# A change to a kernel

A Trainium2 kernel in raw Bass. Each change is traced through the code before it is run; then its result is given, and at the end why.

## The inputs

From the reference program:

~~~python
kernel_name = 'mk_perceiver_d2_seqx_r8_4d8f72'
~~~

The reference program's inputs, by name, type and shape:

~~~text
x: float32 [32, 64, 128]
ctx_1024: float32 [32, 128, 128]
mask_Bx1xSxS2_ik1: int32 [32, 1, 64, 128]
L0_xattn_WQ: float32 [128, 1024]
L0_xattn_WK: float32 [128, 1024]
L0_xattn_WV: float32 [128, 1024]
L0_xattn_WO: float32 [1024, 128]
L0_xattn_bO: float32 [128]
L0_attn_scale1: float32 [128]
L0_attn_scale2: float32 [128]
L0_attn_gamma: float32 [128]
L0_attn_qkv_w: float32 [384, 128]
L0_attn_proj_w: float32 [128, 128]
L0_attn_proj_b: float32 [128]
L0_attn_conv1_w: float32 [256, 128]
L0_attn_conv1_b: float32 [256]
L0_attn_conv2_w: float32 [128, 256]
L0_attn_conv2_b: float32 [128]
L0_ffn_router_w: float32 [128, 4]
L0_ffn_router_b: float32 [4]
L0_ffn_wq: float32 [4, 128, 128]
L0_ffn_bq: float32 [4, 128]
L0_ffn_wk: float32 [4, 128, 128]
L0_ffn_bk: float32 [4, 128]
L0_ffn_wv: float32 [4, 128, 128]
L0_ffn_bv: float32 [4, 128]
L0_ffn_wo: float32 [4, 128, 128]
L0_ffn_bo: float32 [4, 128]
L1_xattn_W_out: float32 [128, 128]
L1_xattn_b_out: float32 [128]
L1_attn_Wq: float32 [128, 128]
L1_attn_bq: float32 [128]
L1_attn_Wk: float32 [128, 128]
L1_attn_bk: float32 [128]
L1_attn_Wv: float32 [128, 128]
L1_attn_bv: float32 [128]
L1_attn_Wo: float32 [128, 128]
L1_attn_bo: float32 [128]
L1_attn_rel_emb: float32 [511, 8]
L1_ffn_ln1_weight: float32 [128]
L1_ffn_ln1_bias: float32 [128]
L1_ffn_ln2_weight: float32 [128]
L1_ffn_ln2_bias: float32 [128]
L1_ffn_qkv_weight: float32 [256, 128]
L1_ffn_proj_weight: float32 [128, 128]
L1_ffn_router_weight: float32 [128, 8]
L1_ffn_moe_w1: float32 [8, 128, 512]
L1_ffn_moe_w2: float32 [8, 512, 128]
~~~

## The kernel

This version passes the check below. Parts that the changes do not touch are left out, as marked.

~~~python
from contextlib import ExitStack
import concourse.bass as bass
from concourse import mybir
from concourse.alu_op_type import AluOpType as ALU
ACT = mybir.ActivationFunctionType
AX = mybir.AxisListType
F32 = mybir.dt.float32
BF16 = mybir.dt.bfloat16
I32 = mybir.dt.int32
U32 = mybir.dt.uint32
B, S, D = 32, 64, 128
KEYS = 128
HEADS = 16
HD = D // HEADS
DK = 64
P = 128
TILES = B * S // P
TB = P // S
PAIRS = HEADS // 2
UCOL = 1024
LN_EPS = 1e-5
RMS_NUM = float(D) ** 0.5 + 1e-6
E0 = 4
E1, TOPK, FFN = 8, 2, 512
# ... lines 25 to 27 left out
ROW7 = D + 2 * (E1 - DENSE)
S5, B5 = B, S
# ... lines 30 to 36 stand in the diff
        ("wq", 512), ("wk", 512), ("wv", 512), ("wo", 512), ("bq", 4), ("bk", 4),
        ("W_outT", 128), ("WqT", 128), ("WkT", 128), ("WvT", 128), ("WoT", 128), ("bq1", 1), ("bk1", 1),
        ("relT", 128), ("q5T", 128), ("k5T", 128), ("v5T", 128), ("proj5T", 128), ("rw5", 8)]
EARLY = 128 + 4 * 1024
OFF, _at = {}, 0
for _n, _w in PACK:
    OFF[_n] = (_at, _w)
    _at += _w
WCOLS = _at
# ... lines 46 to 66 left out
def run_units(eng, units, tiles, step, tail=3, peel=2):
# ... lines 68 to 77 left out
def wait(eng, sem, value):
    if isinstance(value, int):
        if value <= 0:
            return
    else:
        assert value.min_val > 0, "a wait in a loop has to be on a count above zero"
    eng.wait_ge(sem, value)
class Chain:
    def __init__(self, sem):
        self.sem, self.n = sem, 0
    def link(self, eng, ins):
        ins.then_inc(self.sem, 1)
        self.n += 1
        eng.wait_ge(self.sem, self.n)
def bc(ap, shape):
    return ap.broadcast_to(shape)
def build(nc, A, out):
    es = ExitStack()
    with es:
        def sb(name, shape, dt=F32):
            return es.enter_context(nc.sbuf_tensor(name, shape, dt))
        held = []
        def sems(st, prefix, names):
            got = {x: nc.alloc_semaphore(prefix + x) for x in names.split()}
            held.extend(got.values())
            return got
# ... lines 104 to 107 left out
        W = sb("W", [P, WCOLS])
        R = sb("R", [P, RCOLS])
        X = sb("X", [P, TILES, D])
        XnT = sb("XnT", [D, TILES * P])
        nhalf = sb("nhalf", [P, TILES])
# ... lines 113 to 115 left out
        def w(name, lo=0, n=None):
            o, width = OFF[name]
            return W[:, o + lo:o + (lo + n if n is not None else width)]
        def row(name, lo=0, n=None):
            o, width = ROFF[name]
            return R[:, o + lo:o + (lo + n if n is not None else width)]
        ident = w("ident")
        ps4 = es.enter_context(nc.psum_tensor("scores", [P, 4, 512], F32))
        psS = [ps4[:, 2 * i:2 * i + 2, :].rearrange("p b c -> p (b c)") for i in range(2)]
        psT = es.enter_context(nc.psum_tensor("probsT", [P, UCOL], F32))
        psO = es.enter_context(nc.psum_tensor("mixed", [P, 512], F32))
        psM = es.enter_context(nc.psum_tensor("misc", [P, 512], F32))
        def dram(name, shape, dt=F32):
            return nc.dram_tensor(name, shape, dt, kind="Internal").ap()
        shared = dict(nc=nc, A=A, out=out, es=es, early=early, sb=sb, sems=sems, W=W, R=R, X=X, XnT=XnT, ctx=ctx, ctxT=ctxT, nhalf=nhalf, w=w, row=row,
                     ident=ident, ps4=ps4, psS=psS, psT=psT, psO=psO, psM=psM, dram=dram)
        K = type("K", (), shared)
# ... lines 133 to 142 left out
    K.load = K.sems(K.es, "load_", "x weights ctxT ctx rows rest const")
def norm_stats(dve, stats, st6, mv, src, groups, var_ready):
    for t in range(TILES):
        last = dve.bn_stats(st6[:, t, :], src[:, t, :])
    last.then_inc(stats, 1)
    dve.wait_ge(stats, 1)
    for t in range(TILES):
        last = dve.bn_aggr(mv[:, t, :], st6[:, t, :])
        if (t + 1) % (TILES // groups) == 0:
            last.then_inc(var_ready, 1)
def layer_norm(K, tag, router=None, keep=None, src=None, affine=None):
    nc = K.nc
    G = 4
    groups = TILES // G
    src = K.X if src is None else src
    with ExitStack() as st:
        s = K.sems(st, tag, "stats scaled var vareps rstd normed turned copied logits logitsout xT")
        sb = lambda n, sh: st.enter_context(nc.sbuf_tensor(tag + n, sh, F32))
        st6, mv, rstd = sb("st6", [P, TILES, 6]), sb("mv", [P, TILES, 2]), sb("rstd", [P, TILES])
        xn = sb("xn", [P, TILES, D]) if keep is None else keep
        xT = sb("xT", [P, 2, G * P])
        with nc.Block() as block:
            @block.vector
            def _(dve):
                def logits(g):
# ... lines 168 to 171 left out
                for g in range(groups):
# ... lines 173 to 176 left out
                    if affine is not None:
                        rows = xn[:, g * G:(g + 1) * G, :]
# ... lines 179 to 203 left out
            def _(act):
                for g in range(groups):
                    act.wait_ge(s["turned"], g + 1)
                    if router is not None:
                        wait(act, s["logits"], g - 1)
                        act.copy(xT[:, g % 2, :], K.psS[g % 2][:, 0:G * P]).then_inc(s["xT"], 1)
                    act.copy(K.XnT[:, g * G * P:(g + 1) * G * P], K.psS[g % 2][:, 0:G * P]).then_inc(s["copied"], 1)
            @block.gpsimd
            def _(pool):
                for g in range(groups):
                    tiles = slice(g * G, (g + 1) * G)
                    pool.wait_ge(s["var"], g + 1)
                    pool.tensor_scalar(rstd[:, tiles], mv[:, tiles, 1], LN_EPS, None, ALU.add).then_inc(s["vareps"], 1)
                    pool.wait_ge(s["vareps"], g + 1)
                    pool.tensor_tensor(rstd[:, tiles], rstd[:, tiles], K.nhalf[:, tiles], ALU.pow).then_inc(s["rstd"], 1)
UNIT_SEMS = "scored maxed shifted exped turned tcopied mixed recip normed "
class Attention:
    def __init__(self, K, st, s, tag, total, keys, scale, cols=UCOL):
        self.K, self.s, self.total, self.keys, self.scale, self.cols = K, s, total, keys, scale, cols
        self.groups = cols // keys
        nc = K.nc
        self.P = st.enter_context(nc.sbuf_tensor(tag + "P", [P, 2, cols], F32))
        self.PT = st.enter_context(nc.sbuf_tensor(tag + "PT", [P, 2, cols], F32))
        self.mx = st.enter_context(nc.sbuf_tensor(tag + "mx", [P, 2, self.groups], F32))
# ... lines 228 to 236 left out
        mx = self.mx[:, a.up, :]
# ... lines 238 to 249 left out
        dve.tensor_tensor(pr, sc, top, ALU.subtract).then_inc(s["shifted"], 1)
# ... lines 251 to 277 left out
    G = 4
    groups = TILES // G
    with ExitStack() as st:
        s = K.sems(st, "n1_", "stats var vareps rstd normed turned copied pre preout")
        sb = lambda n, sh: st.enter_context(nc.sbuf_tensor("n1_" + n, sh, F32))
        st6, mv, rstd = sb("st6", [P, TILES, 6]), sb("mv", [P, TILES, 2]), sb("rstd", [P, TILES])
        xn = sb("xn", [P, TILES, D])
# ... lines 285 to 289 left out
            def _(sp):
                sp.dma_start(K.X[:, :, :], K.A["x"].rearrange("t p d -> p t d")).then_inc(ld["x"], 16)
                sp.dma_start(K.W[:, 0:P], K.A["wpack"][:, 0:P]).then_inc(ld["x"], 16)
                sp.dma_start(K.W[:, P:EARLY], K.A["wpack"][:, P:EARLY]).then_inc(ld["weights"], 16)
                sp.dma_start(K.ctxT[:, :, :], K.A["ctxT"].rearrange("b d k -> d b k")).then_inc(ld["ctxT"], 16)
                sp.dma_start(K.ctx[:, :, :], K.A["ctx"].rearrange("b k d -> k b d")).then_inc(ld["ctx"], 16)
            @block.vector
            def _(dve):
                dve.wait_ge(ld["x"], 32)
                norm_stats(dve, s["stats"], st6, mv, K.X, groups, s["var"])
                for g in range(groups):
                    dve.wait_ge(s["rstd"], g + 1)
                    for t in range(g * G, (g + 1) * G):
                        last = dve.tensor_scalar(xn[:, t, :], K.X[:, t, :], mv[:, t, 0:1], rstd[:, t:t + 1],
                                                 ALU.subtract, ALU.mult)
                    last.then_inc(s["normed"], 1)
            @block.gpsimd
            def _(pool):
                pool.memset(K.nhalf[:, :], -0.5).then_inc(ld["const"], 1)
                pool.wait_ge(ld["const"], 1)
                for g in range(groups):
                    tiles = slice(g * G, (g + 1) * G)
                    pool.wait_ge(s["var"], g + 1)
                    pool.tensor_scalar(rstd[:, tiles], mv[:, tiles, 1], LN_EPS, None, ALU.add).then_inc(s["vareps"], 1)
                    pool.wait_ge(s["vareps"], g + 1)
                    pool.tensor_tensor(rstd[:, tiles], rstd[:, tiles], K.nhalf[:, tiles], ALU.pow).then_inc(s["rstd"], 1)
# ... lines 316 to 340 left out
            def _(act):
                def turned(g):
                    act.wait_ge(s["turned"], g + 1)
                    act.copy(K.XnT[:, g * G * P:(g + 1) * G * P], K.psS[g % 2][:, 0:G * P]).then_inc(s["copied"], 1)
                for g in range(groups):
                    turned(g)
                    for i in (2 * g, 2 * g + 1):
                        _, _, dst, r, hh = products[i]
                        act.wait_ge(s["pre"], i + 1)
                        act.copy(dst[:, bass.ds(8 * r + hh, 4, 2), :],
                                 psW[i % 2].rearrange("p (c d) -> p c d", c=4)).then_inc(s["preout"], 1)
def stage_cross_wide(K):
    nc, w = K.nc, K.w
    with ExitStack() as st:
        s = K.sems(st, "c1_", UNIT_SEMS + "chain cin gt gtout read rtout scaled y yout xin")
        sb = lambda n, sh, dt=F32: st.enter_context(nc.sbuf_tensor("c1_" + n, sh, dt))
# ... lines 357 to 359 left out
        xs = sb("xs", [P, 2, P])
        GT = sb("GT", [P, 2, TB, HEADS, S])
# ... lines 362 to 366 left out
        at = Attention(K, st, s, "c1_", TOTAL, KEYS, 1.0 / DK ** 0.5)
        M = K.psM
        at.reader = "read", 2
# ... lines 370 to 372 left out
            def _(sp):
                sp.dma_start(K.R[:, :], K.A["rpack"].partition_broadcast(P)).then_inc(K.load["rows"], 16)
                sp.dma_start(K.W[:, EARLY:], K.A["wpack"][:, EARLY:]).then_inc(K.load["rest"], 16)
                sp.wait_ge(K.load["rest"], 16)
# ... lines 377 to 526 left out
def stage_linear(K):
    nc, w, row = K.nc, K.w, K.row
    G, GROUPS = 2, TILES // 2
    N = G * P
    K.Xmid = K.early.enter_context(nc.sbuf_tensor("Xmid", [P, TILES, D], F32))
# ... lines 532 to 534 left out
        sb = lambda n, sh, dt=F32: st.enter_context(nc.sbuf_tensor("l2_" + n, sh, dt))
        Wqkv = sb("Wqkv", [D, 3 * D])
        st6, mv = sb("st6", [P, 2, G, 6]), sb("mv", [P, 2, G, 2])
        rs = sb("rs", [P, 2, 2, G])
        xn = sb("xn", [P, 2, G, D])
# ... lines 540 to 590 left out
                            last = dve.tensor_scalar(KV[:, a.par, i, b, D:], w("headmask"),
                                                     ps[:, TB * D + b:TB * D + b + 1], None, ALU.mult)
# ... lines 593 to 768 left out
def stage_mlp(K):
    nc, w, row = K.nc, K.w, K.row
    G, GROUPS = 2, TILES // 2
    N = G * P
    with ExitStack() as st:
        s = K.sems(st, "m2_", "weights ss scaled rs xn turned xnT h gelu y ya yg ym")
        sb = lambda n, sh, dt=F32: st.enter_context(nc.sbuf_tensor("m2_" + n, sh, dt))
        W1 = sb("W1", [D, 2 * D])
        sq, ss, rs = sb("sq", [P, 2, G, D]), sb("ss", [P, 2, G]), sb("rs", [P, 2, G])
        xn, xnT, hT = sb("xn", [P, 2, G, D]), sb("xnT", [D, 2, N]), sb("hT", [P, 2, 2, N])
# ... lines 779 to 782 left out
        with nc.Block() as block:
# ... lines 784 to 868 left out
            def _(pe):
                def turn(a):
                    if not inside(a):
                        return
                    pe.wait_ge(s["xn"], a.n + 1)
# ... lines 874 to 902 left out
def rank_columns(dve, ch, rank, less, l, E):
    ch.link(dve, dve.memset(less[:, :, :, :], 0.0))
    shape = [P, TILES, E]
    for e in range(E):
        le = l[:, :, e:e + 1]
        if e + 1 < E:
            last = dve.tensor_tensor(less[:, :, e + 1:, e], l[:, :, e + 1:], bc(le, [P, TILES, E - e - 1]), ALU.is_le)
        if e:
            last = dve.tensor_tensor(less[:, :, 0:e, e], l[:, :, 0:e], bc(le, [P, TILES, e]), ALU.is_lt)
    ch.link(dve, last)
    ch.link(dve, dve.tensor_reduce(rank, less[:, :, :, :], AX.X, ALU.add))
def stage_expert_attention(K):
    nc, w, row = K.nc, K.w, K.row
    K.late = K.sems(K.es, "late_", "context")
# ... lines 917 to 995 stand in the diff
            U, TOTAL, TILE_S = E0, TILES * E0, 1
            QT, Ks = sb("QT", [P, 2, E0, P]), sb("Ks", [P, 2, E0, P])
            RK = sb("RK", [P, 2, TB, 4, S])
            Pr, PT = sb("P", [P, 2, UCOL]), sb("PT", [P, 2, UCOL])
            mx = sb("mx", [P, 2, HEADS])
            rl, o = sb("rl", [P, 2, PAIRS, 2]), sb("o", [P, 2, E0, D])
            oT, ya = sb("oT", [D, E0, P]), sb("ya", [P, D])
            boe, wb, yb = sb("boe", [P, E0, D]), sb("wb", [P, E0, D]), sb("yb", [P, 2, D])
# ... lines 1004 to 1009 stand in the diff
                        if n >= TOTAL:
                            return
                        t, e = divmod(n, U)
                        pool.wait_ge(s["kout"], t + 1)
                        wait(pool, s["scored"], TILE_S * (n - 1))
                        pool.tensor_tensor(RK[:, n % 2, :, :, :],
                                           bc(Ks[:, t % 2, e, :].rearrange("p (b k) -> p b k", b=TB).unsqueeze(2), [P, TB, 4, S]),
                                           bc(w("quadmask").unsqueeze(1).unsqueeze(3), [P, TB, 4, S]), ALU.mult).then_inc(
                                               s["kbd"], 1)
                    def weigh(t):
                        pool.wait_ge(s["normed"], U * (t + 1))
                        ob = o[:, t % 2, :, :]
                        pool.tensor_tensor(ob, ob, bc(wtok[:, t, :].unsqueeze(2), [P, E0, D]), ALU.mult).then_inc(
                            s["weighted"], 1)
                    def biases(t):
                        wait(pool, s["wb"], 3 * t)
                        pool.tensor_tensor(wb[:, :, :], boe[:, :, :], bc(wtok[:, t, :].unsqueeze(2), [P, E0, D]),
                                           ALU.mult).then_inc(s["wb"], 1)
                        pool.wait_ge(s["wb"], 3 * t + 1)
                        pool.tensor_tensor(wb[:, 0:2, :], wb[:, 0:2, :], wb[:, 2:4, :], ALU.add).then_inc(s["wb"], 1)
# ... lines 1030 to 1035 stand in the diff
                        t, u = divmod(n, U)
                        keys(n + 1)
                        if u == 1 and t >= 1:
                            weigh(t - 1)
                        if u == 2 and t >= 1:
                            biases(t - 1)
                @block.tensor
# ... lines 1043 to 1054 stand in the diff
                        last.then_inc(s["q"], 1)
                    def keys(t):
                        if t >= TILES:
                            return
                        pe.wait_ge(s["qout"], t + 1)
                        for e in range(E0):
                            last = pe.matmul(M[:, e * P:(e + 1) * P], w("wk", e * D, D), xs(t), start=True, stop=True)
                        last.then_inc(s["k"], 1)
                    def values(t):
# ... lines 1064 to 1066 left out
                        pe.matmul(M[:, :], xs(t), w("wv"), start=True, stop=True).then_inc(s["v"], 1)
                    def score(n):
# ... lines 1069 to 1071 left out
                        wait(pe, s["shifted"], n)
                        pe.wait_ge(s["qout"], t + 1)
                        pe.wait_ge(s["kbd"], n + 1)
# ... lines 1075 to 1082 stand in the diff
                                             RK[rows, n % 2, b, :, :].rearrange("p h k -> p (h k)"), start=False, stop=True,
                                             skip_group_check=True)
                        last.then_inc(s["scored"], 1)
                    def turn(n):
                        if n >= TOTAL:
                            return
                        pe.wait_ge(s["exped"], n + 1)
# ... lines 1090 to 1094 left out
                    def mix(n):
# ... lines 1096 to 1098 left out
                        if n < TOTAL:
                            pe.wait_ge(s["tcopied"], 2 * (n + 1))
                            pe.wait_ge(s["vout"], t + 1)
                            wait(pe, s["normed"], n)
# ... lines 1103 to 1108 left out
                        if u == U - 1 and t >= 1:
                            pe.wait_ge(s["oTc"], t)
                            if n >= TOTAL:
                                pe.wait_ge(s["normed"], TOTAL)
# ... lines 1113 to 1115 left out
                            last.then_inc(s["wo"], 1)
                    def oturn(t):
# ... lines 1118 to 1120 left out
                        pe.wait_ge(s["vout"], min(t + 3, TILES))
                        for e in range(E0):
# ... lines 1123 to 1132 stand in the diff
                        mix(n - 1)
                        turn(n)
                        if u == 0:
                            queries(t + 1)
# ... lines 1137 to 1143 left out
                def _(act):
                    def tcopy(n):
                        if not 0 <= n < TOTAL:
                            return
                        for half in range(2):
                            act.wait_ge(s["turned"], 2 * n + half + 1)
                            wait(act, s["mixed"], n - 1)
                            act.copy(PT[:, n % 2, half * 512:(half + 1) * 512], K.psT[:, half * 512:(half + 1) * 512]).then_inc(
                                s["tcopied"], 1)
                    def exp(n):
                        if n >= TOTAL:
                            return
                        act.wait_ge(s["shifted"], n + 1)
                        act.activation(Pr[:, n % 2, :], Pr[:, n % 2, :], ACT.Exp, scale=0.5).then_inc(s["exped"], 1)
                    def values(t):
# ... lines 1159 to 1162 left out
                        for b in range(TB):
                            for hh in range(2):
                                last = act.copy(Vbd[64 * hh:64 * hh + 64, t % 2, :, :, b, hh, 0:HD],
                                                M[64 * b:64 * b + 64, :].rearrange("p (e c h d) -> p e c h d", e=E0, c=PAIRS,
                                                                                   h=2)[:, :, :, hh, :])
                        last.then_inc(s["vout"], 1)
                    def outT(t):
                        if not 0 <= t < TILES:
                            return
# ... lines 1172 to 1178 stand in the diff
                        if u == 0:
                            outT(t - 2)
# ... lines 1181 to 1184 left out
                def _(dve):
                    def projected(t, ready, dst, bias, done):
                        dve.tensor_tensor(dst[:, t % 2, :, :], M[:, :].rearrange("p (e q) -> p e q", e=E0),
                                          bc(w(bias).unsqueeze(2), [P, E0, P]), ALU.add).then_inc(s[done], 1)
                    def queries(t):
                        if t >= TILES:
                            return
                        dve.wait_ge(s["q"], t + 1)
                        wait(dve, s["scored"], TILE_S * U * (t - 1))
                        projected(t, "q", QT, "bq", "qout")
                    def keys(t):
                        if t >= TILES:
                            return
                        dve.wait_ge(s["k"], t + 1)
                        wait(dve, s["kbd"], U * (t - 1))
                        projected(t, "k", Ks, "bk", "kout")
                    def shift(n):
# ... lines 1202 to 1207 left out
                        wait(dve, s["shifted"], n - 1)
                        dve.tensor_reduce(top, sc, AX.X, ALU.max).then_inc(s["maxed"], 1)
                        wait(dve, s["turned"], 2 * (n - 1))
                        dve.wait_ge(s["maxed"], n + 1)
                        dve.tensor_tensor(pr, sc, bc(top.unsqueeze(3), [P, 4, 4, S]), ALU.subtract).then_inc(s["shifted"], 1)
                    def finish(t):
                        dve.wait_ge(s["wo"], t + 1)
                        dve.wait_ge(s["wb"], 3 * (t + 1))
                        wait(dve, s["xsum"], t)
                        dve.tensor_tensor(ya[:, :], K.psO[:, 384:384 + D], yb[:, t % 2, :], ALU.add).then_inc(s["ysum"], 1)
                        dve.wait_ge(s["ysum"], t + 1)
                        dve.tensor_tensor(K.X[:, t, :], K.X[:, t, :], ya[:, :], ALU.add).then_inc(s["xsum"], 1)
                    def normalise(n):
# ... lines 1221 to 1228 left out
                        wait(dve, s["normed"], n - 1)
                        ps = K.psO[:, 0:144].rearrange("p (c h e) -> p c h e", c=PAIRS, h=2)
                        dve.reciprocal(rl[:, n % 2, :, :], ps[:, :, :, HD]).then_inc(s["recip"], 1)
                        dve.wait_ge(s["recip"], n + 1)
                        wait(dve, s["oT"], t - 1)
# ... lines 1234 to 1244 stand in the diff
                        normalise(n - 2)
                        if u == 1:
                            queries(t + 1)
                        if u == 2:
                            keys(t + 1)
def stage_cross_masked(K):
    layer_norm(K, "n4_")
    nc, w, row = K.nc, K.w, K.row
    with ExitStack() as st:
        s = K.sems(st, "x4_", "masked ones kin vin scored maxed shifted exped turned tcopied mixed wo recip normed "
                              "oT oTc ysum xsum")
        sb = lambda n, sh, dt=F32: st.enter_context(nc.sbuf_tensor("x4_" + n, sh, dt))
        U, TOTAL, HALF, TILE_S = 2, TILES * 2, HEADS // 2, 1
        SCALE = 1.0 / float(D) ** 0.5
        neg, identb = sb("neg", [P, TILES, KEYS], BF16), sb("identb", [P, P], BF16)
        RK = sb("RK", [P, 2, TB, 4, KEYS])
        V1 = sb("V1", [KEYS, 2, TB, HEADS, HD + 1])
        Pr, PT = sb("P", [P, 2, UCOL]), sb("PT", [P, 2, UCOL])
        mx, rl, o = sb("mx", [P, 2, HALF]), sb("rl", [P, 2, HALF]), sb("o", [P, 2, D])
        oT, ya = sb("oT", [D, P]), sb("ya", [P, 2, D])
        M = K.psM
        with nc.Block() as block:
            @block.gpsimd
            def _(pool):
                def keys(t):
                    if t >= TILES:
                        return
                    wait(pool, s["scored"], TILE_S * U * (t - 1))
                    pool.tensor_tensor(RK[:, t % 2, :, :, :],
                                       bc(K.ctxT[:, TB * t:TB * (t + 1), :].unsqueeze(2), [P, TB, 4, KEYS]),
                                       bc(w("quadmask").unsqueeze(1).unsqueeze(3), [P, TB, 4, KEYS]), ALU.mult).then_inc(
                                           s["kin"], 1)
# ... lines 1277 to 1284 left out
                pool.memset(V1[:, :, :, :, HD:HD + 1], 1.0).then_inc(s["ones"], 1)
                pool.wait_ge(s["ones"], 1)
# ... lines 1287 to 1291 left out
            def _(pe):
                def score(n):
# ... lines 1294 to 1301 left out
                    for b in range(TB):
                        for g in range(2):
                            rows = slice(64 * u + 32 * g, 64 * u + 32 * g + 32)
# ... lines 1305 to 1395 left out
                    dve.tensor_tensor(pr, sc, bc(top.unsqueeze(2), [P, HALF, KEYS]), ALU.subtract).then_inc(s["shifted"], 1)
# ... lines 1397 to 1421 left out
def stage_relative(K):
    layer_norm(K, "n5_")
    nc, w, row = K.nc, K.w, K.row
    SPAN, SLOTS5, AHEAD = 96, 8, 4
    dist = K.dram("hbm_dist", (TILES, P, SPAN * HEADS))
    with ExitStack() as st:
# ... lines 1428 to 1430 left out
        sb = lambda n, sh, dt=F32: st.enter_context(nc.sbuf_tensor("u5_" + n, sh, dt))
        GT, GROUPS = 4, TILES // 4
        SCALE = 1.0 / float(HD) ** 0.5
        QT, KT = sb("QT", [D, TILES * P]), sb("KT", [D, TILES * P])
        Vbd = sb("Vbd", [P, TILES, TB, PAIRS, 2, HD + 1])
# ... lines 1436 to 1438 left out
        Pr, PT, mx = sb("P", [P, 2, UCOL]), sb("PT", [P, 2, UCOL]), sb("mx", [P, 2, HEADS])
        rl, o, oT = sb("rl", [P, PAIRS, 2]), sb("o", [P, 2, D]), sb("oT", [D, P])
        bvb, boe = sb("bvb", [D, P]), sb("boe", [P, D])
# ... lines 1442 to 1476 left out
                def keys(t):
                    pool.wait_ge(s["kout"], t // GT + 1)
                    wait(pool, s["scored"], t - 1)
                    pool.tensor_tensor(RK[:, t % 2, :, :, :],
                                       bc(KT[:, t * P:(t + 1) * P].rearrange("p (b k) -> p b k", b=TB).unsqueeze(2),
                                          [P, TB, 8, S]),
                                       bc(w("mask8").unsqueeze(1).unsqueeze(3), [P, TB, 8, S]), ALU.mult).then_inc(s["kin"], 1)
# ... lines 1484 to 1668 left out
                    dve.tensor_tensor(pr, sc, bc(top.unsqueeze(2), [P, HEADS, S]), ALU.subtract).then_inc(s["shifted"], 1)
# ... lines 1670 to 1692 left out
    G = 4
    groups = TILES // G
    with ExitStack() as st:
        s = K.sems(st, "n6_", "stats var scaled rstd normed cols colsout turned copied")
        sb = lambda n, sh: st.enter_context(nc.sbuf_tensor("n6_" + n, sh, F32))
        st6, xn, wb = sb("st6", [P, TILES, 6]), sb("xn", [P, TILES, D]), sb("wb", [D, 2])
# ... lines 1699 to 1701 left out
            def _(dve):
                norm_stats(dve, s["stats"], st6, mv, K.X, groups, s["var"])
                for g in range(groups):
                    dve.wait_ge(s["rstd"], g + 1)
                    for t in range(g * G, (g + 1) * G):
                        last = dve.tensor_scalar(xn[:, t, :], K.X[:, t, :], mv[:, t, 0:1], rstd[:, 0, t:t + 1],
                                                 ALU.subtract, ALU.mult)
                    last.then_inc(s["normed"], 1)
# ... lines 1710 to 1717 left out
                    pool.tensor_tensor(rstd[:, 0, tiles], rstd[:, 0, tiles], K.nhalf[:, tiles], ALU.pow).then_inc(s["rstd"], 1)
                pool.tensor_scalar(rstd[:, 1, :], mv[:, :, 1], LN_EPS, None, ALU.add).then_inc(s["scaled"], 1)
                pool.wait_ge(s["scaled"], groups + 1)
                pool.tensor_tensor(rstd[:, 1, :], rstd[:, 1, :], K.nhalf[:, :], ALU.pow).then_inc(s["rstd"], 1)
            @block.tensor
            def _(pe):
                pe.transpose(K.psM[:, 0:P], K.row("ln1w"), K.ident)
                pe.transpose(K.psM[:, P:2 * P], K.row("ln1b"), K.ident).then_inc(s["cols"], 1)
                for g in range(groups):
                    pe.wait_ge(s["normed"], g + 1)
                    wait(pe, s["copied"], g - 1)
                    for i in range(G):
                        last = pe.transpose(K.psS[g % 2][:, i * P:(i + 1) * P], xn[:, g * G + i, :], K.ident)
                    last.then_inc(s["turned"], 1)
            @block.scalar
            def _(act):
                act.wait_ge(s["cols"], 1)
                act.copy(wb[:, :], K.psM[:, 0:2 * P].rearrange("p (a b) -> p a b", a=2)[:, :, 0]).then_inc(s["colsout"], 1)
                act.wait_ge(s["colsout"], 1)
                for g in range(groups):
                    act.wait_ge(s["turned"], g + 1)
                    act.activation(grouped[:, :, :, 8 * g:8 * g + 8],
                                   K.psS[g % 2][:, 0:G * P].rearrange("p (s u b) -> p u b s", s=8, u=TILES), ACT.Identity,
                                   bias=wb[:, 1:2], scale=wb[:, 0:1]).then_inc(s["copied"], 1)
def moe_ahead(K):
    nc, es = K.nc, K.es
    K.late = K.sems(es, "moe_", "dense const filled preset")
    sb = lambda n, sh: es.enter_context(nc.sbuf_tensor("r7_" + n, sh, F32))
    M = type("M", (), {})
    M.xe = K.dram("hbm_slots", (SLOTS + TOPK * TILES * P, ROW7))
    M.ye = K.dram("hbm_results", (TOPK * TILES * P + SLOTS, D))
    M.w1, M.w2 = sb("w1", [D, DENSE, FFN]), sb("w2", [P, DENSE, FFN // P, D])
    M.less, M.sparse, M.first = sb("less", [P, TILES, E1, E1]), sb("sparse", [P, E1]), sb("first", [P, E1])
    M.offs, M.spare = sb("offs", [P, TOPK, TILES, E1]), sb("spare", [P, TOPK, TILES])
    M.blank = sb("blank", [P, CAP // P, ROW7])
    K.moe = M
def stage_causal(K):
    nc, w, row = K.nc, K.w, K.row
    moe_ahead(K)
    A7 = K.moe
    K.H = K.es.enter_context(nc.sbuf_tensor("H", [P, TILES, D], F32))
    with ExitStack() as st:
        s = K.sems(st, "a6_", "const rep ones q k v qout kout vout kin scored maxed shifted exped turned tcopied mixed "
                              "recip normed oT oTc wo H ysum xsum")
        sb = lambda n, sh, dt=F32: st.enter_context(nc.sbuf_tensor("u6_" + n, sh, dt))
        mv, rstd = sb("mv", [P, TILES, 2]), sb("rstd", [P, 2, TILES])
        norm_twice(K, mv, rstd)
        NB, G, T2 = NB6, 4, 2
        UNITS, GROUPS, GT = TILES // T2, TILES // 4, 4
        SCALE = 1.0 / float(HD) ** 0.5
        QT, KT = sb("QT", [D, TILES * P]), sb("KT", [D, TILES * P])
        Vbd = sb("Vbd", [P, TILES, NB, G, 4, HD + 1])
        RK = sb("RK", [P, 2, T2, NB, 8, S5])
        Pr, PT, mx = sb("P", [P, 2, UCOL]), sb("PT", [P, 2, UCOL]), sb("mx", [P, 2, 32])
        rl, o = sb("rl", [P, 32]), sb("o", [P, 2, T2, D])
        oT = K.XnT[:, :].rearrange("d (s u b) -> d u b s", u=TILES, b=NB6)
        rep, tri = sb("rep", [P, P], BF16), sb("tri", [P, S5], BF16)
# ... lines 1775 to 1965 left out
                    dve.tensor_tensor(pr, sc, bc(top.unsqueeze(2), [P, 32, S5]), ALU.subtract).then_inc(s["shifted"], 1)
# ... lines 1967 to 1999 left out
def stage_moe(K):
    nc, w, row = K.nc, K.w, K.row
    M = K.moe
    xe, ye, sparse, offs, spare, less = M.xe, M.ye, M.sparse, M.offs, M.spare, M.less
    R, FC = CAP // P, FFN // P
    NS = E1 - DENSE
    with ExitStack() as keep:
        rt = lambda n, sh, dt=F32: keep.enter_context(nc.sbuf_tensor("f7_" + n, sh, dt))
        logits, rows = rt("logits", [P, TILES, E1]), rt("rows", [P, TILES, ROW7])
        layer_norm(K, "n7_", router=(w("rw5"), E1, logits), keep=rows[:, :, 0:D], src=K.H, affine=("ln2w", "ln2b"))
        with ExitStack() as st:
# ... lines 2011 to 2029 left out
            with nc.Block() as block:
# ... lines 2031 to 2073 left out
                def _(dve):
# ... lines 2075 to 2146 left out
                    for g in range(4):
                        tiles = slice(4 * g, 4 * g + 4)
# ... lines 2149 to 2252 left out
def kernel(**inputs):
# ... lines 2254 to 2256 left out
    I = {k: np.asarray(v) for k, v in inputs.items()}
# ... lines 2258 to 2262 left out
    p = np.arange(P)
    qkv5 = I["L1_ffn_qkv_weight"].reshape(8, 32, D)
    pack = {
        "WQT": chunked(I["L0_xattn_WQ"].T, 8), "WKT": chunked(I["L0_xattn_WK"].T, 8), "WVT": chunked(I["L0_xattn_WV"].T, 8),
        "WO": chunked(I["L0_xattn_WO"], 8),
# ... lines 2268 to 2274 stand in the diff
        "causal": np.where(np.arange(32)[None, :] > p[:, None], 1.0, 0.0).astype(f),
        "token": (p[:, None] + P * np.arange(16)[None, :]).astype(f),
# ... lines 2277 to 2283 left out
        "bk1": I["L1_attn_bk"][:, None], "relT": np.tile(I["L1_attn_rel_emb"][192:320].T, (16, 1)),
# ... lines 2285 to 2290 left out
    rows = {"bO": "L0_xattn_bO", "gamma": "L0_attn_gamma", "proj_b": "L0_attn_proj_b", "conv2_b": "L0_attn_conv2_b",
# ... lines 2292 to 2310 left out
~~~

## The check

Each version is built for the chip and then run in the instruction-level simulator with its race detector on. The run must end, and the outputs must be finite and agree with the reference within bounds. A version can fail by a data race, a semaphore race, a deadlock, NaN or inf, wrong values, a read of memory that it has not written, or a refusal by the build. The simulator fills memory that was never written with NaN and refuses most reads of bytes that still belong to an earlier tile.

## Change 1, to the kernel above

~~~diff
--- before.py
+++ after.py
@@ -30,7 +30,7 @@
 NB6 = 4
 NEG0, NEG1 = -1e9, -1e20
 PACK = [("ident", 128), ("WQT", 1024), ("WKT", 1024), ("WVT", 1024), ("WO", 1024),
-        ("headmask", 16), ("quadmask", 4), ("mask8", 8), ("batch", 128), ("blockmask", 4), ("tri", 128), ("ones", 128),
+        ("headmask", 16), ("quadmask", 4), ("mask8", 8), ("rowsel", 32), ("blockmask", 4), ("tri", 128), ("ones", 128),
         ("expert", 8), ("repq", 128), ("causal", 32), ("token", 16),
         ("qkvT", 384), ("projT", 128), ("conv1T", 256), ("conv2T", 256),
         ("scale1", 1), ("scale2", 1), ("conv1_b", 2), ("rw", 4),
@@ -917,79 +917,18 @@
     K.mask = K.early.enter_context(nc.sbuf_tensor("mask", [P, TILES, KEYS], I32))
     with ExitStack() as keep:
         rt = lambda n, sh, dt=F32: keep.enter_context(nc.sbuf_tensor("e3_" + n, sh, dt))
-        logits = rt("logits", [P, TILES, E0])
-        layer_norm(K, "n3_", router=(w("rw"), E0, logits))
-        wtok = rt("wtok", [P, TILES, E0])
-        neg, batch = rt("neg", [P, TILES * E0, S], BF16), rt("batch", [P, P], BF16)
+        logits, wtok = rt("logits", [P, TILES, E0]), rt("wtok", [P, TILES, E0])
         Vbd = rt("Vbd", [P, 2, E0, PAIRS, TB, 2, HD + 1])
         bvb = rt("bvb", [P, E0, P])
+        pick, neg = rt("pick", [P, 32, S], BF16), rt("neg", [P, 2, TB, S], BF16)
+        G, groups = 4, TILES // 4
+        st6, mv, rstd = rt("st6", [P, TILES, 6]), rt("mv", [P, TILES, 2]), rt("rstd", [P, TILES])
+        xn = rt("xn", [P, TILES, D])
+        rx, ex, rank = rt("rx", [P, TILES]), rt("ex", [P, TILES, E0]), rt("rank", [P, TILES, E0])
+        less, negm = rt("less", [P, TILES, E0, E0]), rt("negm", [P, TILES * E0])
         with ExitStack() as st:
-            s = K.sems(st, "r3_", "chain shifted exped negated turned copied stored row cleared zeroed batch biases")
-            sb = lambda n, sh, dt=F32: st.enter_context(nc.sbuf_tensor("r3_" + n, sh, dt))
-            mx, ex, rank = sb("mx", [P, TILES]), sb("ex", [P, TILES, E0]), sb("rank", [P, TILES, E0])
-            less, negm = sb("less", [P, TILES, E0, E0]), sb("negm", [P, TILES * E0])
-            negT = sb("negT", [TILES * E0, P], BF16)
-            scratch = K.dram("hbm_negT", (TB, TILES * E0, S), BF16)
-            with nc.Block() as block:
-                @block.vector
-                def _(dve):
-                    ch = Chain(s["chain"])
-                    ch.link(dve, dve.tensor_tensor(logits[:, :, :], logits[:, :, :],
-                                                   bc(row("rb").unsqueeze(1), [P, TILES, E0]), ALU.add))
-                    ch.link(dve, dve.tensor_reduce(mx[:, :], logits[:, :, :], AX.X, ALU.max))
-                    dve.tensor_tensor(ex[:, :, :], logits[:, :, :], bc(mx[:, :].unsqueeze(2), [P, TILES, E0]),
-                                      ALU.subtract).then_inc(s["shifted"], 1)
-                    rank_columns(dve, ch, rank[:, :, :], less, logits, E0)
-                    ch.link(dve, dve.tensor_scalar(rank[:, :, :], rank[:, :, :], float(TOPK), None, ALU.is_lt))
-                    dve.tensor_scalar(negm[:, :], rank[:, :, :].rearrange("p t e -> p (t e)"), 1.0, -NEG0, ALU.subtract,
-                                      ALU.mult).then_inc(s["negated"], 1)
-                    dve.wait_ge(s["exped"], 1)
-                    ch.link(dve, dve.tensor_reduce(mx[:, :], ex[:, :, :], AX.X, ALU.add))
-                    ch.link(dve, dve.reciprocal(mx[:, :], mx[:, :]))
-                    ch.link(dve, dve.tensor_tensor(ex[:, :, :], ex[:, :, :], rank[:, :, :], ALU.mult))
-                    ch.link(dve, dve.tensor_tensor(wtok[:, :, :], ex[:, :, :], bc(mx[:, :].unsqueeze(2), [P, TILES, E0]),
-                                                   ALU.mult))
-                @block.gpsimd
-                def _(pool):
-                    pool.memset(neg[:, :, :].rearrange("p r k -> p (r k)").bitcast(F32), 0.0).then_inc(s["cleared"], 1)
-                    pool.memset(Vbd[:, :, :, :, :, :, :], 0.0).then_inc(s["zeroed"], 1)
-                    pool.wait_ge(s["zeroed"], 1)
-                    for hh in range(2):
-                        pool.memset(Vbd[64 * hh:64 * hh + 64, :, :, :, :, hh, HD].rearrange("p x e c b -> p (x e c b)"), 1.0).then_inc(
-                            s["zeroed"], 1)
-                        pool.wait_ge(s["zeroed"], hh + 2)
-                @block.tensor
-                def _(pe):
-                    for e in range(E0):
-                        last = pe.transpose(K.psO[:, e * P:(e + 1) * P], row("bv", e * D, D), K.ident)
-                    last.then_inc(s["biases"], 1)
-                    pe.wait_ge(s["negated"], 1)
-                    pe.transpose(K.psM[0:TILES * E0, 0:P], negm[:, :], K.ident).then_inc(s["turned"], 1)
-                @block.scalar
-                def _(act):
-                    act.wait_ge(s["shifted"], 1)
-                    act.activation(ex[:, :, :], ex[:, :, :], ACT.Exp).then_inc(s["exped"], 1)
-                    act.wait_ge(s["turned"], 1)
-                    act.copy(negT[:, :], K.psM[0:TILES * E0, 0:P]).then_inc(s["copied"], 1)
-                    act.wait_ge(s["biases"], 1)
-                    act.copy(bvb[:, :, :], K.psO[:, :].rearrange("p (e d) -> p e d", e=E0))
-                    act.wait_ge(s["batch"], 48)
-                    act.copy(batch[:, :], w("batch"))
-                @block.sync
-                def _(sp):
-                    lo = OFF["batch"][0]
-                    for r in range(1, 4):
-                        sp.dma_start(K.W[32 * r:32 * r + TB, lo:lo + P], K.A["wpack"][0:TB, lo:lo + P]).then_inc(s["batch"], 16)
-                    sp.wait_ge(s["copied"], 1)
-                    sp.dma_start(scratch.rearrange("b r k -> r b k"), negT[:, :].rearrange("r (b k) -> r b k", b=TB)).then_inc(
-                        s["stored"], 16)
-                    sp.wait_ge(s["stored"], 16)
-                    sp.wait_ge(s["cleared"], 1)
-                    for r in range(4):
-                        sp.dma_start(neg[32 * r:32 * r + TB, :, :], scratch).then_inc(s["row"], 16)
-                    sp.wait_ge(s["row"], 64)
-                    sp.dma_start(K.mask[:, :, :], K.A["mask"].rearrange("t p k -> p t k")).then_inc(K.late["context"], 16)
-        with ExitStack() as st:
+            q = K.sems(st, "r3_", "stats var vareps rstd normed turned copied logits logitsout chain shifted exped "
+                                  "negated negturned negout zeroed pick biases biasc")
             s = K.sems(st, "e3_", "bias biasout scored maxed shifted exped turned tcopied mixed wo recip normed "
                                   "q qout k kout v vout kbd weighted oT oTc wb ysum xsum")
             sb = lambda n, sh, dt=F32: st.enter_context(nc.sbuf_tensor("e3_" + n, sh, dt))
@@ -1004,6 +943,9 @@
             M = K.psM
             xs = lambda t: K.XnT[:, t * P:(t + 1) * P]
             with nc.Block() as block:
+                @block.sync
+                def _(sp):
+                    sp.dma_start(K.mask[:, :, :], K.A["mask"].rearrange("t p k -> p t k")).then_inc(K.late["context"], 16)
                 @block.gpsimd
                 def _(pool):
                     def keys(n):
@@ -1030,6 +972,19 @@
                         pool.wait_ge(s["wb"], 3 * t + 2)
                         wait(pool, s["ysum"], t - 1)
                         pool.tensor_tensor(yb[:, t % 2, :], wb[:, 0, :], wb[:, 1, :], ALU.add).then_inc(s["wb"], 1)
+                    pool.memset(Vbd[:, :, :, :, :, :, :], 0.0).then_inc(q["zeroed"], 1)
+                    pool.wait_ge(q["zeroed"], 1)
+                    for hh in range(2):
+                        pool.memset(Vbd[64 * hh:64 * hh + 64, :, :, :, :, hh, HD].rearrange("p x e c b -> p (x e c b)"), 1.0).then_inc(
+                            q["zeroed"], 1)
+                        pool.wait_ge(q["zeroed"], hh + 2)
+                    for g in range(groups):
+                        tiles = slice(g * G, (g + 1) * G)
+                        pool.wait_ge(q["var"], g + 1)
+                        pool.tensor_scalar(rstd[:, tiles], mv[:, tiles, 1], LN_EPS, None, ALU.add).then_inc(q["vareps"], 1)
+                        pool.wait_ge(q["vareps"], g + 1)
+                        pool.tensor_tensor(rstd[:, tiles], rstd[:, tiles], K.nhalf[:, tiles], ALU.pow).then_inc(q["rstd"], 1)
+                    pool.tensor_copy(pick[:, :, :], bc(w("rowsel").unsqueeze(2), [P, 32, S])).then_inc(q["pick"], 1)
                     keys(0)
                     pool.wait_ge(s["biasout"], 1)
                     for n in range(TOTAL + U):
@@ -1043,12 +998,35 @@
                 def _(pe):
                     def biases():
                         for e in range(E0):
-                            last = pe.matmul(M[:, e * P:(e + 1) * P], bvb[:, e, :], w("wo", e * D, D), start=True, stop=True)
+                            last = pe.transpose(K.psT[:, e * P:(e + 1) * P], row("bv", e * D, D), K.ident)
+                        last.then_inc(q["biases"], 1)
+                        pe.wait_ge(q["biasc"], 1)
+                        for e in range(E0):
+                            last = pe.matmul(K.psT[:, 512 + e * P:512 + (e + 1) * P], bvb[:, e, :], w("wo", e * D, D), start=True,
+                                             stop=True)
                         last.then_inc(s["bias"], 1)
+                    def turn_rows(g):
+                        pe.wait_ge(q["normed"], g + 1)
+                        wait(pe, q["copied"], g - 1)
+                        for i in range(G):
+                            last = pe.transpose(K.psS[g % 2][:, i * P:(i + 1) * P], xn[:, g * G + i, :], K.ident)
+                        last.then_inc(q["turned"], 1)
+                    def route(g):
+                        pe.wait_ge(q["copied"], g + 1)
+                        wait(pe, q["logitsout"], g)
+                        for i in range(G):
+                            last = pe.matmul(K.psO[:, i * E0:(i + 1) * E0], xs(g * G + i), w("rw"), start=True, stop=True)
+                        last.then_inc(q["logits"], 1)
+                    def masks():
+                        pe.wait_ge(q["negated"], 1)
+                        for r in range(4):
+                            for i in range(2):
+                                last = pe.matmul(K.psO[32 * r:32 * r + 32, i * P:(i + 1) * P], negm[:, 32 * i:32 * i + 32], K.ident,
+                                                 start=True, stop=True)
+                        last.then_inc(q["negturned"], 1)
                     def queries(t):
                         if t >= TILES:
                             return
-                        pe.wait_ge(s["biasout"], 1)
                         wait(pe, s["oTc"], t - 2)
                         for e in range(E0):
                             last = pe.matmul(M[:, e * P:(e + 1) * P], w("wq", e * D, D), xs(t), start=True, stop=True)
@@ -1075,8 +1053,8 @@
                         tiles = [(r, b, slice(32 * r, 32 * r + 32), slice(64 * b, 64 * b + 64)) for b in range(TB) for r in range(4)]
                         bank = lambda r, cols: K.ps4[cols, r, 0:256]
                         for r, b, rows, cols in tiles:
-                            pe.matmul(bank(r, cols).rearrange("p (h k) -> p h k", h=4), batch[rows, cols],
-                                      bc(neg[rows, n, :].unsqueeze(1), [32, 4, S]), start=True, stop=False,
+                            pe.matmul(bank(r, cols).rearrange("p (h k) -> p h k", h=4), pick[rows, n % 32, :],
+                                      bc(neg[rows, n // 32, b, :].unsqueeze(1), [32, 4, S]), start=True, stop=False,
                                       skip_group_check=True)
                         for r, b, rows, cols in tiles:
                             last = pe.matmul(bank(r, cols), QT[rows, t % 2, e, cols],
@@ -1123,10 +1101,22 @@
                             last = pe.transpose(M[:, e * P:(e + 1) * P], o[:, t % 2, e, :], K.ident)
                         last.then_inc(s["oT"], 1)
                     biases()
+                    turn_rows(0)
+                    turn_rows(1)
+                    route(0)
                     queries(0)
+                    turn_rows(2)
+                    route(1)
+                    turn_rows(3)
+                    route(2)
+                    route(3)
                     keys(0)
                     values(0)
+                    masks()
+                    pe.wait_ge(q["pick"], 1)
+                    pe.wait_ge(q["negout"], 1)
                     score(0)
+                    pe.wait_ge(s["biasout"], 1)
                     for n in range(TOTAL + U + 1):
                         t, u = divmod(n, U)
                         score(n + 1)
@@ -1172,7 +1162,18 @@
                         act.wait_ge(s["oT"], t + 1)
                         wait(act, s["wo"], t)
                         act.copy(oT[:, :, :], M[:, :].rearrange("p (e q) -> p e q", e=E0)).then_inc(s["oTc"], 1)
+                    act.wait_ge(q["biases"], 1)
+                    act.copy(bvb[:, :, :], K.psT[:, 0:512].rearrange("p (e d) -> p e d", e=E0)).then_inc(q["biasc"], 1)
+                    for g in range(groups):
+                        act.wait_ge(q["turned"], g + 1)
+                        act.copy(K.XnT[:, g * G * P:(g + 1) * G * P], K.psS[g % 2][:, 0:G * P]).then_inc(q["copied"], 1)
+                    act.wait_ge(q["shifted"], 1)
+                    act.activation(ex[:, :, :], ex[:, :, :], ACT.Exp).then_inc(q["exped"], 1)
+                    act.wait_ge(q["zeroed"], 3)
                     values(0)
+                    act.wait_ge(q["negturned"], 1)
+                    act.copy(neg[:, :, :, :], K.psO[:, 0:2 * P].rearrange("p (i b k) -> p i b k", i=2, b=TB)).then_inc(
+                        q["negout"], 1)
                     for n in range(TOTAL + U + 1):
                         t, u = divmod(n, U)
                         tcopy(n - 1)
@@ -1234,11 +1235,42 @@
                         dve.tensor_tensor(o[:, t % 2, u, :].rearrange("p (c h d) -> p c h d", c=PAIRS, h=2), ps[:, :, :, 0:HD],
                                           bc(rl[:, n % 2, :, :].unsqueeze(3), [P, PAIRS, 2, HD]), ALU.mult).then_inc(
                                               s["normed"], 1)
+                    def route(g):
+                        dve.wait_ge(q["logits"], g + 1)
+                        dve.tensor_copy(logits[:, g * G:(g + 1) * G, :],
+                                        K.psO[:, 0:G * E0].rearrange("p (g e) -> p g e", g=G)).then_inc(q["logitsout"], 1)
+                    norm_stats(dve, q["stats"], st6, mv, K.X, groups, q["var"])
+                    for g in range(groups):
+                        dve.wait_ge(q["rstd"], g + 1)
+                        for t in range(g * G, (g + 1) * G):
+                            last = dve.tensor_scalar(xn[:, t, :], K.X[:, t, :], mv[:, t, 0:1], rstd[:, t:t + 1],
+                                                     ALU.subtract, ALU.mult)
+                        last.then_inc(q["normed"], 1)
+                        if g:
+                            route(g - 1)
+                    queries(0)
+                    route(groups - 1)
+                    ch = Chain(q["chain"])
+                    dve.wait_ge(q["logitsout"], groups)
+                    ch.link(dve, dve.tensor_tensor(logits[:, :, :], logits[:, :, :],
+                                                   bc(row("rb").unsqueeze(1), [P, TILES, E0]), ALU.add))
+                    ch.link(dve, dve.tensor_reduce(rx[:, :], logits[:, :, :], AX.X, ALU.max))
+                    dve.tensor_tensor(ex[:, :, :], logits[:, :, :], bc(rx[:, :].unsqueeze(2), [P, TILES, E0]),
+                                      ALU.subtract).then_inc(q["shifted"], 1)
+                    rank_columns(dve, ch, rank[:, :, :], less, logits, E0)
+                    ch.link(dve, dve.tensor_scalar(rank[:, :, :], rank[:, :, :], float(TOPK), None, ALU.is_lt))
+                    dve.tensor_scalar(negm[:, :], rank[:, :, :].rearrange("p t e -> p (t e)"), 1.0, -NEG0, ALU.subtract,
+                                      ALU.mult).then_inc(q["negated"], 1)
+                    keys(0)
+                    dve.wait_ge(q["exped"], 1)
+                    ch.link(dve, dve.tensor_reduce(rx[:, :], ex[:, :, :], AX.X, ALU.add))
+                    ch.link(dve, dve.reciprocal(rx[:, :], rx[:, :]))
+                    ch.link(dve, dve.tensor_tensor(ex[:, :, :], ex[:, :, :], rank[:, :, :], ALU.mult))
+                    ch.link(dve, dve.tensor_tensor(wtok[:, :, :], ex[:, :, :], bc(rx[:, :].unsqueeze(2), [P, TILES, E0]),
+                                                   ALU.mult))
                     dve.wait_ge(s["bias"], 1)
-                    dve.tensor_tensor(boe[:, :, :], M[:, :].rearrange("p (e d) -> p e d", e=E0),
+                    dve.tensor_tensor(boe[:, :, :], K.psT[:, 512:1024].rearrange("p (e d) -> p e d", e=E0),
                                       row("bo").rearrange("p (e d) -> p e d", e=E0), ALU.add).then_inc(s["biasout"], 1)
-                    queries(0)
-                    keys(0)
                     for n in range(TOTAL + U + 2):
                         t, u = divmod(n, U)
                         shift(n)
@@ -2268,7 +2300,7 @@
         "ident": np.eye(P, dtype=f), "headmask": (p[:, None] // HD == np.arange(HEADS)).astype(f),
         "quadmask": (p[:, None] % 32 // HD == np.arange(4)).astype(f), "mask8": (p[:, None] % 64 // HD == np.arange(8)).astype(f),
         "blockmask": (p[:, None] // 32 == np.arange(4)).astype(f),
-        "batch": (p[:, None] == p[None, :] // S).astype(f), "tri": (p[:, None] < p[None, :]).astype(f),
+        "rowsel": (p[:, None] % 32 == np.arange(32)).astype(f), "tri": (p[:, None] < p[None, :]).astype(f),
         "ones": np.ones((P, P), f),
         "expert": np.broadcast_to(np.arange(8, dtype=f), (P, 8)),
         "repq": (p[:, None] == p[None, :] % 32).astype(f),
~~~

### Trace

1. The hunks in order.
- `PACK`: `"batch", 128` becomes `"rowsel", 32`; later offsets fall by 96 columns.
- Stage head: `layer_norm` and the router block go, with `scratch`, `negT`, `batch`. New buffers in `keep`: `pick` [P,32,64] bf16, `neg` [P,2,2,64] bf16, `st6`, `mv`, `rstd`, `xn`, `rx`, `ex`, `rank`, `less`, `negm`. New semaphore set `q`.
- Sync: the `K.mask` load moves in.
- GpSimd: `Vbd` memsets, `rstd` groups, copy into `pick`.
- TensorE: `biases` uses `psT`; `turn_rows` (`psS`), `route` and `masks` (`psO`) are new; `queries` loses its `biasout` wait.
- `score`: operands become `pick` and `neg[rows, n // 32, b, :]`.
- TensorE prologue: new order, waits on `pick`, `negout`, `biasout`.
- ScalarE prologue: `bvb`, `XnT`, `ex`, `values(0)`, `neg`.
- VectorE prologue: norm, `route`, router chain, `boe` from `psT[:, 512:1024]`.
- Host: `rowsel[p, j] = (p % 32 == j)`.

2. Waits lost with the removed blocks include two block ends, `batch`, `copied`, `stored`, `cleared`, `row`, and `biasout` in `queries`. The block ends covered `XnT`, `logits`, `wtok`, `neg`, `Vbd` and `bvb`. Each is taken below.

3. Does the prologue hang? `TILES` = 16, `groups` = 4. TensorE order: biases, turn 0, turn 1, route 0, queries 0, turn 2, route 1, turn 3, route 2, route 3, keys 0, values 0, masks. VectorE order: norm 0, norm 1, route 0, norm 2, route 1, norm 3, route 2, queries 0, route 3.
- VectorE route 0 needs `logits` 1, which needs `copied` 1, `turned` 1, `normed` 1: available.
- turn 2 needs `normed` 3, raised after VectorE route 0, and `copied` 1.
- TensorE route 1 needs `copied` 2 and `logitsout` 1. turn 3 needs `normed` 4, raised after VectorE route 1, which needs `logits` 2, issued before turn 3.
- route 3 needs `logitsout` 3, from VectorE route 2, which needs `logits` 3, issued just before.
- keys 0 needs `qout` 1. VectorE `keys(0)` follows `negated` and needs `k` 1.
- ScalarE's `ex` needs `shifted`, raised before VectorE `keys(0)`. `exped` therefore does not depend on `values(0)`.
- The waits of both `values` functions are left out. The printed waits form no cycle.

4. `psS` and `XnT`. turn 2 rewrites `psS[0]` after `wait(pe, q["copied"], 1)`, turn 3 rewrites `psS[1]` after `copied` 2. `route(g)` reads `xs(4g..4g+3)` after `copied` g+1. `queries(0)` follows route 0's wait. By route 3 TensorE has waited for `copied` 4, which covers every later `xs(t)` and frees `ps4` for `score(0)`.

5. `psO` in `route`. Four matmuls write columns 0:4 up to 12:16 of one bank, each with `start=True, stop=True`. The Trainium skill, "PSUM — Partial Sum Buffer", states that a first matmul clears bits and leaves data, so all four results survive. `wait(pe, q["logitsout"], g)` holds the next group until VectorE has copied the last.

6. Can `masks` overwrite `psO` while VectorE route 3 reads it? `masks` waits on `negated` 1. VectorE raises that after `dve.wait_ge(q["logitsout"], groups)`, so the read has completed. ScalarE reads `psO[:, 0:256]` after `negturned` 1, and TensorE waits on `negout` 1 before `score(0)` and all later `mix` writes.

7. Are the `masks` matmuls sound? `negm[:, 32i:32i+32]` is [128,32], `ident` is [128,128], the output is [32,128] at partitions 0, 32, 64, 96. The Trainium skill, "TensorE: Matmul & The Clock Gate", gives the output's start partition as the column tile, at those four positions. All eight use 128 rows, so no two row tiles share the bank. The result is `psO[32r+j, 128i+p] = negm[p, 32i+j]`. All 128 partitions and 256 columns are written before the copy, so `neg` needs no memset.

8. Values of the mask. `neg[32r+j, i, b, k] = negm[64b+k, 32i+j]`. `pick[p, j, :]` is 1 where `p % 32 == j`. With `n = 4t+e`, matching `(t e)` in `negm`: n=0 takes i=0, j=0; n=37 takes i=1, j=5, column 37 (t=9, e=1); n=63 takes i=1, j=31. The product `pick[rows, n % 32, :].T @ neg[rows, n // 32, b, :]` gives `negm[64b+k, n]` on all 64 output partitions, as `batch` selected row b before. Stationary [32,64] and moving [32,4,64] are both bf16 and start at partition 32r; each r has its own bank. The guard for `score(64)` is left out; the old index `neg[rows, n, :]` had size 64 and `n // 32` would be 2. The value −1e9 is rounded to bf16 as in `negT`.

9. `pick`. GpSimd reads `W` and writes SBUF, no PSUM. TensorE waits on `pick` 1. `EARLY` is 4224, below the moved columns, and the host key is renamed alike.

10. `psT`, 1024 fp32, two banks. Transposes fill bank 0; ScalarE copies after `biases` 1; the matmuls wait on `biasc` 1 and fill bank 1; VectorE reads after `bias` 1. `turn(0)` follows `pe.wait_ge(s["biasout"], 1)`. The removed wait in `queries` guarded `M`, which `biases` no longer touches. GpSimd still waits on `biasout` before reading `boe`.

11. `M`. TensorE queries 0 writes, VectorE reads after `q` 1, keys 0 writes after `qout` 1. The wait between VectorE's key read and `values(0)` is left out.

12. `Vbd`. The memsets raise `zeroed` to 3 and ScalarE waits for 3 before `values(0)`. TensorE reads it after `vout`.

13. Is `wtok` ordered for GpSimd? The last `ch.link` waits for its write; then come `biasout` and every `s["normed"]`. GpSimd waits on `biasout` 1 before its loop, which covers `weigh` and `biases`.

14. Same-engine neighbours on VectorE.
- `mv`: `bn_aggr` raises `var`, GpSimd raises `rstd`, VectorE waits on it. `var` sits on the last instruction of each group.
- `logits`: the add follows `logitsout` 4.
- `rx`: read by the `ex` subtraction, rewritten after `exped` 1, which follows `shifted`.
- `rank`: linked before `negm` and the `ex` product; both only read it.
- `ex`: written by ScalarE, read after `exped`.
- `xn`: read by TensorE after `normed`.
- `K.X`: rewritten in `finish` after `wo`, long after `normed` 4 has passed through TensorE.

15. Semaphores. Each name in `q` has one incrementing engine, and the prefix `r3_` separates it from `s`. The set drops from 11 + 12 names to 20. The mask load keeps its `then_inc(K.late["context"], 16)`; its waiter is left out.

16. Space per partition. Added while the main block lives: `xn` 8192, `pick` 4096, `neg` 512, `less` 1024, `st6` 384, `mv` 128, `rstd` 64, `rx` 64, `ex`, `rank`, `negm` 256 each: 15232 bytes. Freed: old `neg` 8192, `batch` 256, `W` 384: 8832. Growth is 6400 bytes; the total cannot be formed.

17. Weighing. No printed line shows an unordered access, a cycle, an unwritten read or a wrong index. The riskiest new access is `masks` writing `psO` between VectorE's `route` read and ScalarE's copy. It is closed by `pe.wait_ge(q["negated"], 1)` in front and `pe.wait_ge(q["negout"], 1)` behind. Left open are the unseen waits in `values` and the SBUF total. The forecast is a pass.

Verdict before the run: it passes the check (chance of passing: 77 in 100).

### Result

The version passed the check.

## Why change 1 passed

A near version failed with a data race:

~~~text
RaceCondition: Serialization hazard (Pool instruction with Q7 core 0 writing SBUF partitions 64-79 then Pool instruction with Q7 core 4 writing SBUF partitions 64-79): the earlier instruction is Pool instruction #177 and engine Pool is only synchronized with Pool instructions through #175 when the current instruction issues; two Q7 cores both reading, or both writing, the same 16 SBUF partitions at the same time can corrupt data and hang the Pool engine (seen on trn2 hardware). Make the Pool engine wait for the earlier instruction's completion before it issues the current one.
Earlier instruction:
[cut]
~~~

From that version to this one:

~~~diff
--- before.py
+++ after.py
@@ -978,4 +978,5 @@
                         pool.memset(Vbd[64 * hh:64 * hh + 64, :, :, :, :, hh, HD].rearrange("p x e c b -> p (x e c b)"), 1.0).then_inc(
                             q["zeroed"], 1)
+                        pool.wait_ge(q["zeroed"], hh + 2)
                     for g in range(groups):
                         tiles = slice(g * G, (g + 1) * G)
~~~

The thinnest place is the run of GpSimd memsets on `Vbd`, moved into the main block. The two fills `pool.memset(Vbd[64 * hh:64 * hh + 64, ...], 1.0)` start at partitions 0 and 64. The rule: in a Pool compute instruction the Q7 cores are counted from the operand's start partition, so the hh=1 fill writes partitions 64-79 with core 0, while an operand starting at partition 0 puts them on core 4. The message states that two cores writing the same 16 partitions at once can corrupt data and hang the engine. The Trainium skill, "GPSIMD Engine Reference", states that consecutive Pool instructions are no barrier between cores.

`pool.wait_ge(q["zeroed"], hh + 2)` waits for 2, then 3, so each fill completes before the next Pool instruction issues. The old block had the same wait on `s["zeroed"]`.

The near version lacked it. There #177 (core 0, partitions 64-79) is the hh=1 fill: the added wait covers only the two fills, and only this one starts at partition 64. #175, two instructions earlier, fits the zeroing memset, the last one waited for. The later instruction is likely `pool.tensor_scalar(rstd[:, tiles], ...)`, whose `q["var"]` wait follows VectorE only. The hazard goes by partitions, not bytes: `rstd` and `Vbd` are different tensors. The passing version was not run on a chip.

The trace in hindsight. One count is false: step 15 gives `q` 20 names, and the two printed strings hold 12 + 7 = 19; the forecast did not rest on it. Steps 3 to 10 carried the forecast by closing the hang, `psO`, `psT` and the mask indices. The trace missed the risk that the near version exposes: step 12 reads `zeroed` only as ScalarE's gate and never quotes `pool.wait_ge(q["zeroed"], hh + 2)`, and step 14 checks neighbours on VectorE alone. Step 17 ranked `masks` as riskiest. Steps 3, 8, 11 and 15 rested on left-out lines (the `values` waits, the `score(64)` guard, the mask waiter), and step 16 had no total. The pass settles these for the build and the simulator: the space fits, no race was reported, the values agree.

To carry over. When GpSimd instructions are moved or given new neighbours, compare the start partitions of consecutive Pool operands.
